# A change to a kernel

A Trainium2 kernel in raw Bass. Each change is traced through the code before it is run; then its result is given, and at the end why.

## The inputs

From the reference program:

~~~python
kernel_name = 'mk_gnn_resnorm_d4_gnn_r8_260f5a'
~~~

The reference program's inputs, by name, type and shape:

~~~text
x: float32 [1250, 512]
src: int32 [21250]
dst: int32 [21250]
edge_attr_4: float32 [21250, 4]
edge_attr_8: float32 [21250, 8]
L0_gnn_W_gat: float32 [512, 512]
L0_gnn_att_src: float32 [8, 64]
L0_gnn_att_dst: float32 [8, 64]
L0_gnn_gat_bias: float32 [512]
L0_gnn_bn_gamma: float32 [512]
L0_gnn_bn_beta: float32 [512]
L0_gnn_W_skip: float32 [512, 512]
L0_gnn_b_skip: float32 [512]
L1_gnn_W_up0: float32 [128, 128]
L1_gnn_W_up1: float32 [128, 128]
L1_gnn_W_mlp1: float32 [8, 64]
L1_gnn_W_mlp2: float32 [64, 64]
L1_gnn_W_mlp3: float32 [64, 64]
L1_gnn_W_mlp4: float32 [64, 512]
L1_gnn_W_out0: float32 [256, 128]
L1_gnn_W_out1: float32 [256, 128]
L2_gnn_W: float32 [512, 512]
L2_gnn_a: float32 [1024, 1]
L2_gnn_base_w: float32 [512, 512]
L2_gnn_spline_w: float32 [512, 512, 8]
L3_gnn_w: float32 [512, 1024]
~~~

## The kernel

This version passes the check below. Parts that the changes do not touch are left out, as marked.

~~~python
import numpy as np
import concourse.bass as bass
from concourse import mybir
from contextlib import ExitStack
N, D, E = 1250, 512, 21250
H, C = 8, 64
MUL, HID = 128, 64
NP, NB = 125, 10
KT = D // 128
EC = E // NP
GT = 4
GS = GT * 128
G = (E + NB * (GS - 1)) // GS
G += G % 2
RW = 16
R_DL, R_SRCF, R_SRCI, R_Y, R_F = 0, 1, 2, 4, 8
# ... lines 17 to 22 left out
NSPL = 8
STEP = 2.0 / 5
KAPPA = (1.0 / 6.0) ** (1.0 / 3.0)
# ... lines 26 to 42 left out
NSM = 17
# ... lines 44 to 51 stand in the diff
assert E + NDB * 127 <= NT * 128 and G % 4 == 0
assert NP * NB == N and NP * EC == E and ROUNDS * SB == EC and ROUNDS % 2 == 1
class Chain:
    def __init__(self, eng, sem):
        self.eng, self.sem, self.n, self.i, self.per, self.at = eng, sem, 0, None, 0, 0
    def link(self, ins):
        ins.then_inc(self.sem, 1)
        self.at += 1
        if self.i is None:
            self.n, self.at = self.n + self.at, 0
            self.eng.wait_ge(self.sem, self.n)
        else:
            self.eng.wait_ge(self.sem, self.i * self.per + (self.n + self.at))
    def trail(self, ins):
        ins.then_inc(self.sem, 1)
        self.at += 1
        self.eng.wait_ge(self.sem, (0 if self.i is None else self.i * self.per) + (self.n + self.at - 1))
    def enter(self, i, per):
        self.i, self.per, self.at = i, per, 0
    def leave(self, times):
        assert self.at == self.per, (self.at, self.per)
        self.n += times * self.per
        self.i, self.at = None, 0
def build(nc, a, out):
# ... lines 76 to 81 left out
    X = mybir.AxisListType.X
    ctx = ExitStack()
    with ctx:
        def sb(name, shape, dt=f32):
            return ctx.enter_context(nc.sbuf_tensor(name, shape, dt))
        def dram(name, shape, dt=f32):
            return nc.dram_tensor(name, shape, dt, kind="Internal").ap()
        def sem(name):
            return ctx.enter_context(nc.semaphore(name))
        recs = dram("recs", (128 * NT, RW))
        as_rows = dram("as_rows", (2 * H, N))
        uv_rows = dram("uv_rows", (2 * H, N))
        den_rows = dram("den_rows", (H, N))
        rec_rows = dram("rec_rows", (H, N))
        h3_rows = dram("h3_rows", (G // 2, 128, GS))
# ... lines 97 to 107 stand in the diff
        gcol = sb("gcol", [NDB, 1])
# ... lines 109 to 116 left out
        upper = sb("upper", [128, 128])
        ones = sb("ones", [128, 192])
# ... lines 119 to 123 left out
        outdeg, big, keep = (sb(name, [NP, NB]) for name in ("outdeg", "big", "keep"))
        btot, bend, bslot = (sb(name, [NP, NB]) for name in ("btot", "bend", "bslot"))
        bsel, bnode = sb("bsel", [NP, NB, MAXBIG]), sb("bnode", [NP, NB, MAXBIG])
        blist, bred = sb("blist", [NP, 2, 128]), sb("bred", [NP, 2, MAXBIG])
# ... lines 128 to 132 left out
        deg = sb("deg", [NP, NB])
        ARENA = 29550
        arena_at = -(-nc.sbuf_base // 32) * 32
        arena = sb("arena", [128, ARENA])
        def at(off, shape, dt=f32):
            size = int(np.prod(shape[1:]))
            words = size if dt in (f32, f32r, i32, u32) else (size + 1) // 2
            assert off + words <= ARENA
            v = arena[:shape[0], off:off + words]
            if dt != f32:
                v = v.bitcast(dt)
            if len(shape) == 3:
                v = v.rearrange("p (a b) -> p a b", a=shape[1])
            if len(shape) == 4:
                v = v.rearrange("p (a b c) -> p a b c", a=shape[1], b=shape[2])
            return v
        PS = ctx.enter_context(nc.psum_tensor("PS", [128, 8, 512], f32))
# ... lines 150 to 254 left out
        junk2 = at(18800, [NP, 2, N], bf16)
# ... lines 256 to 267 stand in the diff
        z_hi = nc.alloc_sbuf_tensor_at("z_hi", [128, NB, D], f32r, offset=arena_at + 4 * 18896)
        z_lo = nc.alloc_sbuf_tensor_at("z_lo", [128, NB, D], f32r, offset=cnt_at)
        big_z = nc.alloc_sbuf_tensor_at("big_z", [128, D], f32r, offset=cnt_at + 4 * NB * D)
        big_cnt = nc.alloc_sbuf_tensor_at("big_cnt", [128, N], f32r, offset=arena_at + 4 * 3072)
        big_row = cnt_all[:, 2 * (NB + 1) * D:2 * (NB + 1) * D + N]
        big_zrow = at(29020, [128, D])
        fin = at(2048, [NP, 2, D])
# ... lines 275 to 277 left out
        s_aggT_ok = sem("s_aggT_ok")
# ... lines 279 to 282 left out
        s_basis_ok = sem("s_basis_ok")
# ... lines 284 to 291 left out
        s_cols_cp = sem("s_cols_cp")
# ... lines 293 to 299 stand in the diff
        s_dve_chain = sem("s_dve_chain")
# ... lines 301 to 307 stand in the diff
        s_ft_cp = sem("s_ft_cp")
# ... lines 309 to 325 left out
        s_l2_agg = sem("s_l2_agg")
# ... lines 327 to 355 left out
        s_rows_cp = sem("s_rows_cp")
# ... lines 357 to 363 stand in the diff
        s_scattered0 = sem("s_scattered0")
        s_scattered1 = sem("s_scattered1")
        s_silu_ok = sem("s_silu_ok")
# ... lines 367 to 369 left out
        s_lane_ok = sem("s_lane_ok")
# ... lines 371 to 380 stand in the diff
        s_tpw_ps = sem("s_tpw_ps")
# ... lines 382 to 395 left out
        s_w0_in = sem("s_w0_in")
# ... lines 397 to 404 stand in the diff
        s_xt_cp = sem("s_xt_cp")
# ... lines 406 to 412 left out
        s_y2_cp = sem("s_y2_cp")
# ... lines 414 to 417 left out
        s_big_ok = sem("s_big_ok")
        s_big_ps = sem("s_big_ps")
        s_cntrow_out = sem("s_cntrow_out")
# ... lines 421 to 426 stand in the diff
        NCH = -(-NDG // DGB) * 4
# ... lines 428 to 453 left out
        mm_no = {key: k + 1 for k, key in enumerate(products_in_order())}
        silu_no = {key: k + 1 for k, key in enumerate(silus_in_order())}
# ... lines 456 to 458 left out
            return hid2_of[n // 2 % 2][:, n % 2, :]
# ... lines 460 to 467 stand in the diff
        def _(sp):
# ... lines 469 to 472 left out
            sp.dma_start(x_sb[:, HB:, :], a["x"].rearrange("(b p) n -> p b n", p=NP)[:, HB:, :]).then_inc(s_x_in1, 16)
# ... lines 474 to 483 left out
            sp.dma_start(w_skip, kview(a["L0_gnn_W_skip"])).then_inc(s_small_in, 16)
# ... lines 485 to 497 left out
            def load_row(h):
                sp.dma_start(as_b[:, h % 2, :], as_rows[h:h + 1, :].to_broadcast([NP, N])).then_inc(s_asb_in0, 16)
# ... lines 500 to 513 left out
            for q in range(2):
                sp.dma_start(UV[:, 1, q, :], uv_rows[1 + q * H:2 + q * H, :].to_broadcast([NP, N])).then_inc(s_uv_in1, 16)
# ... lines 516 to 526 left out
            sp.dma_start(w_o0, kview(a["L1_gnn_W_out0"])).then_inc(s_w1_in, 16)
            sp.dma_start(w_o1, kview(a["L1_gnn_W_out1"])).then_inc(s_w1_in, 16)
            sp.dma_start(w_l2, kview(a["L2_gnn_W"])).then_inc(s_wl2_in, 16)
            sp.dma_start(a2r[:], a["L2_gnn_a"].rearrange("(r p) k -> r (p k)", p=128)).then_inc(s_wl2_in, 16)
# ... lines 531 to 543 left out
            with sp.Fori(0, G // 4 - 1) as i:
                for par in range(2):
                    sp.wait_ge(s_gidx_ok, i * 2 + (par + 1))
                    load_recs(i * 2 + (par + 2), par)
# ... lines 548 to 577 stand in the diff
                sp.dma_start(z_rows[N + b * NP:N + (b + 1) * NP, :], z_lo[:NP, b, :].bitcast(f32)).then_inc(s_zrow_out, 16)
            for b in range(NB):
                sp.wait_ge(s_x_ok, 3 * NB + b + 1)
                sp.dma_start(out[b * NP:(b + 1) * NP, :], x_sb[:, b, :]).then_inc(s_out_done, 16)
            sp.wait_ge(s_out_done, 16 * NB)
        @block.gpsimd
        def _(pool):
# ... lines 585 to 595 left out
            for r in range(4):
# ... lines 597 to 602 stand in the diff
            pool.iota(iota2[:].rearrange("p (c t) -> p c t", t=2), pattern=[[1, NT], [0, 2]], base=0, channel_multiplier=0,
                      allow_small_or_imprecise_dtypes=True)
            pool.iota(cen[:], pattern=[[1, NSPL]], base=0, channel_multiplier=0, allow_small_or_imprecise_dtypes=True)
            pool.iota(node_no[:], pattern=[[NP, NB]], base=0, channel_multiplier=1, allow_small_or_imprecise_dtypes=True)
            pool.wait_ge(s_const0, 1)
            pool.affine_select(out=upper[:], in_=upper[:], compare_op=ALU.is_gt, fill=0.0, base=0,
# ... lines 609 to 627 left out
            with pool.Fori(0, H // 2 - 1) as i:
                pool.wait_ge(s_head_free, i * 2 + 4)
                pool.nop(nofuse=True)
                for q in range(2):
                    pool.dma_start(den_rows[bass.ds(i * 2 + q, 1), :], drow[q * C:q * C + 1, :]).then_inc(s_den_io, 16)
                pool.wait_ge(s_den_io, i * 96 + 32)
                pool.nop(nofuse=True)
                pool.dma_start(dcol[:], den_rows[bass.ds(i * 2, 2), :].rearrange("h (p j) -> p h j", p=NP)).then_inc(s_den_io, 16)
                pool.wait_ge(s_rrow_ok, i + 1)
                pool.nop(nofuse=True)
                pool.dma_start(rec_rows[bass.ds(i * 2, 2), :].rearrange("h (p j) -> p h j", p=NP), rcol[:]).then_inc(s_den_io, 16)
# ... lines 639 to 656 left out
            pool.dma_start(rrow[0:C, :], rec_rows[H - 2:H - 1, :].to_broadcast([C, N])).then_inc(s_den_io, 16)
# ... lines 658 to 680 left out
            pool.wait_ge(s_big_ok, 3)
            pool.wait_ge(s_cntrow_out, 16)
            pool.nop(nofuse=True)
            pool.indirect_dma_start(out=big_row, out_offset=None, in_=cnt_rows,
                                    in_offset=bass.IndirectOffsetOnAxis(bidx_c[:, 0:1], 0)).then_inc(s_bigrow_in, 16)
# ... lines 686 to 690 left out
        def _(pe):
# ... lines 692 to 1008 left out
            def scat(m, n):
                pe.wait_ge(s_prod_ok, n + (TP + 1))
                pe.wait_ge(s_sel_ok, n + (2 * TP + 1))
                s, bank = m % 4, out_bank[m % 4]
# ... lines 1013 to 1103 left out
            for hf in range(2):
                pe.wait_ge(s_uv2_in, 6 + 4 * (hf + 1))
                for k in range(NB):
                    pe.wait_ge(s_p2_ok, hf * NB + k + 1)
                    for f in range(2):
                        ins = agg_part(x_feat(k, f), 4 * hf + 2 * f, k, hf * HB * NP, (hf + 1) * HB * NP)
                        if k == NB - 1:
                            ins.then_inc(s_l2_agg, 1)
            def column_sums():
# ... lines 1113 to 1117 left out
                ins.then_inc(s_l2_agg, 1)
# ... lines 1119 to 1123 left out
            ins.then_inc(s_l2_agg, 1)
            pe.wait_ge(s_psum_ok, NB)
# ... lines 1126 to 1166 stand in the diff
                    pe.wait_ge(s_xt_cp, 3 * NB + b - 1)
# ... lines 1168 to 1188 stand in the diff
                    ins = t.matmul(PS[:NP, ZB[c % len(ZB)], :], xT3[:, k, c * NP:(c + 1) * NP], w_near[:, k, :],
# ... lines 1190 to 1193 left out
            def self_part(b):
                if b >= len(SB4):
                    pe.wait_ge(s_y3_cp, b - len(SB4) + 1)
# ... lines 1197 to 1199 left out
            def near_part(b):
                if b >= 2:
                    pe.wait_ge(s_y3_cp, b - 1)
                for k in range(NB):
                    if b == 0:
                        pe.wait_ge(s_p3_ok, k + 1)
                    for z, first in ((z_hi, k == 0), (z_lo, False)):
                        t.matmul(PS[:NP, 3 * (b % 2), :], cnt50[:NP, k, b * NP:(b + 1) * NP], z[:NP, k, :], start=first, stop=False)
            def gathered_part(b):
                if b == 0:
# ... lines 1210 to 1220 stand in the diff
                    self_part(len(SB4) - 1)
                gathered_part(b)
                if b >= 1 and b + len(SB4) - 1 < NB:
                    self_part(b + len(SB4) - 1)
        @block.scalar
        def _(act):
            A = nc.scalar.activation
            act.dma_start(x_sb[:, 0:HB, :], a["x"].rearrange("(b p) n -> p b n", p=NP)[:, 0:HB, :]).then_inc(s_x_in, 16)
            act.dma_start(w_gat, kview(a["L0_gnn_W_gat"])).then_inc(s_w0_in, 16)
            def ln_sqrt(layer, b):
                act.wait_ge(s_ln_var, (layer - 1) * NB + b + 1)
                A(rstd[:, b:b + 1], mv[:, b, 1:2], ACT.Sqrt, bias=epsc[:NP, :]).then_inc(s_ln_sd, 1)
# ... lines 1233 to 1278 left out
            def quad_out(q, bank):
                n0, n1 = q * 512, min(N, (q + 1) * 512)
                act.wait_ge(s_r4_ps, q + 1)
                A(rows4[:, n0:n1], PS[:NP, bank, 0:n1 - n0], ACT.Copy).then_inc(s_r4_cp, 1)
# ... lines 1283 to 1309 left out
            for n in range(NPAIR):
# ... lines 1311 to 1314 left out
                b, part = (n - SKIP0) // (2 * (KT + 1)), (n - SKIP0) % (2 * (KT + 1))
# ... lines 1316 to 1436 left out
            def xup_out(b):
# ... lines 1438 to 1440 left out
                A(xup_st[:, b % 2, :], PS[:NP, 2 + b % 2, :], ACT.Copy, scale=float(MUL) ** -0.5).then_inc(s_xup_cp, 1)
# ... lines 1442 to 1451 left out
            A(w_o0[:, 1, :], w_o0[:, 1, :], ACT.Copy, scale=3.0 ** -0.5).then_inc(s_wo_ok, 1)
            def scaled_onehots(m, par, n, n4, group):
# ... lines 1454 to 1456 left out
                if m % 4 == 0:
                    act.wait_ge(s_sel_ok, n + (2 * TP))
                    for q in range(4):
                        ins = A(eq4[:, m // 4, q * DB:(q + 1) * DB], iota_dst[:, 0:DB], ACT.Abs,
                                bias=gslot[:, par, (m + q) * RW + R_DL:(m + q) * RW + R_DL + 1])
                    ins.then_inc(s_eq_ok, 1)
                    act.wait_ge(s_eq_ok, n4 + n4 - 1)
                    A(eq4[:, m // 4, :], eq4[:, m // 4, :], ACT.Relu, scale=-1.0, bias=1.0).then_inc(s_eq_ok, 1)
                    act.wait_ge(s_eq_ok, n4 + n4)
                act.wait_ge(s_scat_done, n + 1)
                for y in range(4):
                    ins = A(sel4[:, s, y * DB:(y + 1) * DB], eq4[:, m // 4, s * DB:(s + 1) * DB], ACT.Copy,
                            scale=gslot[:, par, c + R_Y + y:c + R_Y + y + 1])
# ... lines 1470 to 1503 left out
            HW = HB * NP
# ... lines 1505 to 1511 left out
            for u in range(2 * NB):
# ... lines 1513 to 1515 left out
                A(e2[:, u % 2, :], t2[:, u % 2, :], ACT.Exp, bias=c2[:, 0, u % NB:u % NB + 1]).then_inc(s_e2_ok, 1)
                if u == 2:
                    half_rows(1)
            for hf in range(2):
                for f in range(2):
                    b0 = 4 * hf + 2 * f
                    act.wait_ge(s_l2_agg, 2 * hf + f + 1)
                    A(aggT[:, f, hf * HW:(hf + 1) * HW], PS[:, b0:b0 + 2, :].rearrange("p a n -> p (a n)")[:, 0:HW], ACT.Copy)\
# ... lines 1524 to 1549 stand in the diff
            def kept_counts(k):
                A(cnt50[:NP, k, :], cnt_s[:, k, :], ACT.Copy, scale=keep[:, k:k + 1]).then_inc(s_p3_ok, 1)
# ... lines 1552 to 1560 left out
            for b in range(NB):
                x3_in(b)
                for c in ((HB,), (HB + 1, HB + 2), (HB + 3, HB + 4))[b] if b < 3 else ():
                    ln_sqrt(3, c)
# ... lines 1565 to 1571 stand in the diff
                if b >= 1:
# ... lines 1573 to 1583 left out
        def _(dve):
            v = nc.vector
            ch = Chain(dve, s_dve_chain)
# ... lines 1587 to 1601 left out
            v.tensor_tensor(tot_e[:, 1:NDB], cum_e[:, 1:NDB, EC - 1], cum_e[:, 0:NDB - 1, EC - 1], ALU.subtract).then_inc(s_tot_ok, 1)
# ... lines 1603 to 1653 left out
            v.tensor_tensor(tot[:, 1:NBK], cum_k[:, 1:NBK, EC - 1], cum_k[:, 0:NBK - 1, EC - 1], ALU.subtract).then_inc(s_tot_ok, 1)
# ... lines 1655 to 1861 left out
            def bn_factors(k0, k1, part):
                scl, shf, bias = scl1[:, k0:k1], shf1[:, k0:k1], bnp[:, 0, k0:k1]
# ... lines 1864 to 1888 left out
            def ln_stats(b):
                link(v.bn_stats(bst[:, b, :], x_sb[:, b, :]))
                v.bn_aggr(mv[:, b, :], bst[:, b, :]).then_inc(s_ln_var, 1)
            def layernorm(layer, add, had=0):
                n0 = (layer - 1) * NB
                for b in range(NB + 1):
# ... lines 1895 to 1897 left out
                    if b >= 1:
                        dve.wait_ge(s_ln_sd, n0 + b)
                        link(v.reciprocal(rstd[:, b - 1:b], rstd[:, b - 1:b]))
                        v.tensor_scalar(x_sb[:, b - 1, :], x_sb[:, b - 1, :], mv[:, b - 1, 0:1], rstd[:, b - 1:b],
                                        ALU.subtract, ALU.mult).then_inc(s_x_ok, 1)
                dve.wait_ge(s_x_ok, n0 + NB)
            def add1(b):
                dve.wait_ge(s_o_ps, b + 1)
                v.tensor_tensor(x_sb[:, b, :], x_sb[:, b, :], PS[:NP, 6 + b % 2, :], ALU.add).then_inc(s_o_cp, 1)
# ... lines 1907 to 1915 left out
            dve.sem_inc(s_prod_ok, TP)
            dve.sem_inc(s_scat_done, 4)
            dve.sem_inc(s_sel_ok, 2 * TP)
            dve.sem_inc(s_gsum_ok, 4)
# ... lines 1920 to 1931 left out
            def vector_products(j):
                xg, w, pr = of_pair(j)
                v.tensor_tensor(pr[:, :, :, 1:4, :], w[:, :, :, 1, :].unsqueeze(3).to_broadcast([128, 2, 2, 3, MUL]),
                                xg[:, :, 1:4, :].unsqueeze(2).to_broadcast([128, 2, 2, 3, MUL]), ALU.mult).then_inc(s_prod_ok, 2)
# ... lines 1936 to 1956 left out
            dve.sem_inc(s_acc_done, 1)
            oscale = SILU2 * HID ** -0.5 * (2 * MUL) ** -0.5 / 10.0
            def add2(b):
                dve.wait_ge(s_y1_ps, b + 1)
                v.scalar_tensor_tensor(x_sb[:, b, 0:MUL], PS[:NP, 4 + b % 2, 0:MUL], oscale, x_sb[:, b, 0:MUL], ALU.mult, ALU.add)
                xv = x_sb[:, b, MUL:D].rearrange("p (u m) -> p m u", m=3)
# ... lines 1963 to 1968 left out
            HW = HB * NP
            mt2 = at(27000, [NP, NB])
            def half_terms(hf):
# ... lines 1972 to 1981 left out
                v.tensor_tensor(uv[:, bs, 0], sc[:, bs, 0], mt2[:, bs], ALU.subtract)
                link(v.scalar_tensor_tensor(uv[:, bs, 1], sc[:, bs, 0], SLOPE, mt2[:, bs], ALU.mult, ALU.subtract))
                dve.sem_inc(s_uv2_ok, 1)
            half_terms(0)
# ... lines 1986 to 1992 stand in the diff
                    dve.wait_ge(s_psum_ok, j - 1)
# ... lines 1994 to 2008 left out
            dve.wait_ge(s_l2_agg, 5)
# ... lines 2010 to 2013 left out
# ... lines 2014 to 2070 stand in the diff
                link(v.tensor_copy(btot[:], PS[:NP, 0, 16:16 + NB]))
                link(v.tensor_tensor_scan(bend[:], ones[:NP, :NB], btot[:], 0.0, ALU.mult, ALU.add))
                link(v.tensor_tensor(bslot[:], bend[:], btot[:], ALU.subtract))
                link(v.tensor_tensor(bslot[:], bslot[:], PS[:NP, 0, 0:NB], ALU.add))
                link(v.tensor_tensor(bsel[:], bslot[:].unsqueeze(2).to_broadcast([NP, NB, MAXBIG]),
                                     iota_dst[:NP, 0:MAXBIG].unsqueeze(1).to_broadcast([NP, NB, MAXBIG]), ALU.is_equal))
                link(v.tensor_tensor(bsel[:], bsel[:], big[:].unsqueeze(2).to_broadcast([NP, NB, MAXBIG]), ALU.mult))
                link(v.tensor_tensor(bnode[:], bsel[:], node_no[:].unsqueeze(2).to_broadcast([NP, NB, MAXBIG]), ALU.mult))
                v.tensor_reduce(bred[:, 0, :], bnode[:].rearrange("p k r -> p r k"), X, ALU.add)
                link(v.tensor_reduce(bred[:, 1, :], bsel[:].rearrange("p k r -> p r k"), X, ALU.add))
                v.tensor_copy(blist[:].rearrange("p q (g r) -> p q g r", g=4)[:, :, :, 0:MAXBIG],
                              bred[:].unsqueeze(2).to_broadcast([NP, 2, 4, MAXBIG])).then_inc(s_big_ok, 1)
            def index_big():
                dve.wait_ge(s_big_ps, 2)
                v.tensor_copy(bidx_c[:], PS[:, 0, 32:33])
                for g in range(4):
                    r = slice(32 * g, 32 * g + 32)
                    v.tensor_scalar(bidx_z[r], PS[r, 0, 32:33], float(N * (g % 2)), None, ALU.add)
                v.tensor_copy(bvalid[:], PS[:, 0, 33:34]).then_inc(s_big_ok, 1)
            def rows_big():
                dve.wait_ge(s_bigrow_in, 16)
                dve.wait_ge(s_big_ok, 3)
                v.tensor_scalar(big_row[0:64], big_row[0:64], 0x7F80, None, ALU.bitwise_and)
                link(v.tensor_scalar(big_row[64:128], big_row[64:128], 0x7F, None, ALU.bitwise_and))
                v.tensor_scalar(big_cnt[:], big_row, bvalid[:], None, ALU.mult).then_inc(s_big_ok, 1)
# ... lines 2096 to 2124 stand in the diff
_INS = ("x", "src", "dst", "edge_attr_4", "edge_attr_8", "L0_gnn_W_gat", "L0_gnn_att_src", "L0_gnn_att_dst",
# ... lines 2126 to 2150 left out
~~~

## The check

Each version is built for the chip and then run in the instruction-level simulator with its race detector on. The run must end, and the outputs must be finite and agree with the reference within bounds. A version can fail by a data race, a semaphore race, a deadlock, NaN or inf, wrong values, a read of memory that it has not written, or a refusal by the build. The simulator fills memory that was never written with NaN and refuses most reads of bytes that still belong to an earlier tile.

## Change 1, to the kernel above

~~~diff
--- before.py
+++ after.py
@@ -44,8 +44,11 @@
 AHEAD = 3
 EXACT = 4096
 MAXBIG = 8
-ZB = (3, 4, 5, 6, 7, 0)
+ZB = (7, 3, 4, 5, 6)
 SB4 = (1, 2, 7, 6)
+SUBS = 2 * (NSPL + 1)
+HD = D // 2
+PAIR_BANKS = ((7, 0, 1), (3, 4, 5))
 assert E // (EXACT + 1) <= MAXBIG
 assert NB % WR == 0 and G % 4 == 0
 HB = NB // 2
@@ -97,11 +100,11 @@
         xup = dram("xup", (N, D))
         cnt_rows = dram("cnt_rows", (N, N), u16)
         z_rows = dram("z_rows", (2 * N, D))
+        t_rows = dram("t_rows", (SUBS, 128, 4 * HD))
         x_sb = sb("x_sb", [NP, NB, D])
         cnt_at = -(-nc.sbuf_base // 32) * 32
         cnt_all = sb("cnt_d", [128, NB * SPAN], u16)
         cnt_d = cnt_all[:NP, :]
-        base_w = cnt_all[:, 0:2 * KT * D].bitcast(f32)
         cnt_s = sb("cnt_s", [NP, NB, N], u16)
         gld = sb("gld", [128, 2, TP * RW])
         gpk = sb("gpk", [1, 2, G // 2], i32)
@@ -256,12 +259,14 @@
         aggT = at(16600, [128, KT, N])
         rden2 = at(21700, [128, N])
         Psum = at(25500, [NP, N])
-        w_sp = at(12500, [128, 2, KT * D])
-        basis_at = [at(o, [128, KT * HB * NP]) for o in (27000, 5000)]
-        silu_at = (basis_at[0], at(7500, [128, KT * HB * NP]))
-        sv, sa, sbb, sa2, sb2 = (at(o, [128, KT * HB * NP]) for o in (10000, 0, 2500, 21600, 24100))
+        w_sp = tuple(at(o, [128, 8 * HD]) for o in (12500, 14548, 22952))
+        basis = tuple(at(o, [128, 2, HB * NP]) for o in (25000, 26250, 27500))
+        sums = tuple(cnt_all[:, o:o + 16 * NP].bitcast(f32).rearrange("p (s b n) -> p s b n", s=4, b=2) for o in (0, 16 * NP))
+        sv, sa, sbb, sb2 = (at(o, [128, 2, HB * NP]) for o in (0, 1250, 2500, 6250))
+        sa2 = (at(3750, [128, 2, HB * NP]), at(5000, [128, 2, HB * NP]))
+        part = cnt_all[:NP, 32 * NP:32 * NP + 8 * HD].bitcast(f32).rearrange("p (s n) -> p s n", s=4)
         cen = sb("cen", [128, NSPL])
-        cslot = sb("cslot", [128, 2])
+        knee = sb("knee", [128, 2])
         w_self = at(0, [128, KT, D])
         w_near = at(16848, [128, KT, D])
         cnt50 = nc.alloc_sbuf_tensor_at("cnt50", [128, NB, N], f32r, offset=arena_at + 4 * 4328)
@@ -293,7 +298,6 @@
         s_cols_ps = sem("s_cols_ps")
         s_const0 = sem("s_const0")
         s_consts = sem("s_consts")
-        s_cslot_ok = sem("s_cslot_ok")
         s_dst_in = sem("s_dst_in")
         s_den_io = sem("s_den_io")
         s_den_ps = sem("s_den_ps")
@@ -301,7 +305,6 @@
         s_e2_ok = sem("s_e2_ok")
         s_e_ok = sem("s_e_ok")
         s_empty_ok = sem("s_empty_ok")
-        s_fin_ok = sem("s_fin_ok")
         s_h3_out2 = sem("s_h3_out2")
         s_h3_end = sem("s_h3_end")
         s_h3_out3 = sem("s_h3_out3")
@@ -357,7 +360,6 @@
         s_rows_out = sem("s_rows_out")
         s_rows_ps = sem("s_rows_ps")
         s_rrow_ok = sem("s_rrow_ok")
-        s_sa_ok = sem("s_sa_ok")
         s_scat_done = sem("s_scat_done")
         s_eq_ok = sem("s_eq_ok")
         s_sel_ok = sem("s_sel_ok")
@@ -371,10 +373,8 @@
         s_lane_cp = sem("s_lane_cp")
         s_wt_ps = sem("s_wt_ps")
         s_sp_free = sem("s_sp_free")
-        s_sq2_ok = sem("s_sq2_ok")
         s_st_ok = sem("s_st_ok")
         s_st_ps = sem("s_st_ps")
-        s_sv_ok = sem("s_sv_ok")
         s_t2_ok = sem("s_t2_ok")
         s_t_ok = sem("s_t_ok")
         s_tot_ok = sem("s_tot_ok")
@@ -397,8 +397,6 @@
         s_wl2_in = sem("s_wl2_in")
         s_small_in = sem("s_small_in")
         s_r4_cp = sem("s_r4_cp")
-        s_wsp_in0 = sem("s_wsp_in0")
-        s_wsp_in1 = sem("s_wsp_in1")
         s_x_in = sem("s_x_in")
         s_x_in1 = sem("s_x_in1")
         s_x_ok = sem("s_x_ok")
@@ -421,6 +419,13 @@
         s_zrow_out = sem("s_zrow_out")
         s_bigrow_in = sem("s_bigrow_in")
         s_z_ps = sem("s_z_ps")
+        s_cube_ok = sem("s_cube_ok")
+        s_evac = sem("s_evac")
+        s_pairs_done = sem("s_pairs_done")
+        s_wsp_in = sem("s_wsp_in")
+        s_tw_in = sem("s_tw_in")
+        s_tw_out = sem("s_tw_out")
+        s_terms_ok = sem("s_terms_ok")
         s_gath = [sem(f"s_gath{k}") for k in range(2 * GT)]
         s_h3_out = [s_h3_out0, s_h3_out1, s_h3_out2, s_h3_out3]
         block = ctx.enter_context(nc.Block())
@@ -460,8 +465,8 @@
         def kview(w):
             return w.rearrange("(k p) n -> p k n", p=128)
         DEN_IO = 96 * (H // 2 - 1)
-        def y2_bank(half, b):
-            return (b + 6 + 5 * half) % 8
+        def w_part(g, i):
+            return w_sp[g % 3][:, i * HD:(i + 1) * HD]
         def bass_row(v, p):
             return v.rearrange("(a n) -> a n", a=1).to_broadcast([p, v.shape[0]])
         @block.sync
@@ -548,30 +553,39 @@
                     sp.wait_ge(s_tpw_ps, i * (2 * TP) + TP * (par + 1))
                     load_h3(i * 2 + (par + 2), par)
             sp.wait_ge(s_p2_ok, 2 * NB)
-            spl = a["spline_wT"].rearrange("q (k p) n -> q p k n", p=128)
-            def spline_weights(q, slot):
-                sp.dma_start(w_sp[:, slot, :].rearrange("p (k n) -> p k n", k=KT),
-                             spl[bass.ds(q, 1), :, :, :].rearrange("q p k n -> (q p) k n"))\
-                  .then_inc(s_wsp_in0 if slot == 0 else s_wsp_in1, 16)
-            spline_weights(0, 1)
+            spl = a["spline_wT"].rearrange("q (c k p) n -> q k p c n", c=2, k=2)
+            bas = a["base_wT"].rearrange("(c k p) n -> k p c n", c=2, k=2)
+            def spline_weights(g):
+                q, kk = g % SUBS // 2 - 1, g % 2
+                if g >= 1:
+                    sp.wait_ge(s_wsp_in, 16 * g)
+                sp.dma_start(w_sp[g % 3][:, 0:4 * HD].rearrange("p (c n) -> p c n", c=2), bas[kk] if q < 0 else spl[q, kk])\
+                  .then_inc(s_wsp_in, 16)
+            for g in range(3):
+                spline_weights(g)
             sp.wait_ge(s_psum_ok, NB)
-            sp.dma_start(base_w.rearrange("p (k n) -> p k n", k=KT), kview(a["base_wT"])).then_inc(s_wl2_in, 16)
-            spline_weights(1, 0)
             sp.dma_start(cnt_rows.rearrange("(b p) n -> p b n", p=NP), cnt_s[:]).then_inc(s_cntrow_out, 16)
-            with sp.Fori(0, NSPL // 2 - 1) as i:
-                for par in range(2):
-                    sp.wait_ge(s_sp_free, i * 2 + (par + 3))
-                    spline_weights(i * 2 + (par + 2), 1 - par)
-            with sp.Fori(0, NSPL // 2) as i:
-                for par in range(2):
-                    sp.wait_ge(s_sp_free, i * 2 + (NSPL + par + 1))
-                    spline_weights(i * 2 + par, 1 - par)
+            for g in range(2 * SUBS):
+                if g < SUBS:
+                    if g >= 1:
+                        sp.wait_ge(s_tw_out, 16 * g)
+                    sp.wait_ge(s_basis_ok, g + 1)
+                    sp.dma_start(t_rows[g], w_sp[g % 3][:, 4 * HD:]).then_inc(s_tw_out, 16)
+                n = g + 3
+                if n < 2 * SUBS:
+                    sp.wait_ge(s_sp_free, g + 1)
+                    spline_weights(n)
+                    if n >= SUBS:
+                        sp.wait_ge(s_tw_out, 16 * min(SUBS, n - 2))
+                        if n > SUBS:
+                            sp.wait_ge(s_tw_in, 16 * (n - SUBS))
+                        sp.dma_start(w_sp[n % 3][:, 4 * HD:], t_rows[n - SUBS]).then_inc(s_tw_in, 16)
             wl3 = a["w_l3T"].rearrange("(q k p) n -> q p k n", p=128, q=2)
-            sp.wait_ge(s_silu_ok, 3)
-            sp.wait_ge(s_sv_ok, 2 * NSPL)
+            sp.wait_ge(s_silu_ok, 4)
+            sp.wait_ge(s_terms_ok, 5 * 4 * NSPL - 4)
             sp.dma_start(w_near, wl3[1]).then_inc(s_wl2_in, 16)
-            sp.wait_ge(s_basis_ok, 2 * NSPL)
-            sp.wait_ge(s_wl2_in, 64)
+            sp.wait_ge(s_basis_ok, 2 * SUBS)
+            sp.wait_ge(s_wl2_in, 48)
             sp.dma_start(w_self, wl3[0]).then_inc(s_wl2_in, 16)
             for b in range(NB):
                 sp.wait_ge(s_zlo_ok, b + 1)
@@ -597,6 +611,8 @@
                 pool.memset(w64[:, r:r + 1], float(64 ** r))
             for r in range(WP):
                 pool.memset(w32[:, r:r + 1], float(32 ** r))
+            pool.memset(knee[:, 0:1], 2 * KAPPA)
+            pool.memset(knee[:, 1:2], KAPPA)
             pool.memset(gidx[:], 0).then_inc(s_const0, 1)
             pool.iota(iota_src[:], pattern=[[1, N]], base=0, channel_multiplier=0, allow_small_or_imprecise_dtypes=True)
             pool.iota(iota_dst[:], pattern=[[1, NP]], base=0, channel_multiplier=0, allow_small_or_imprecise_dtypes=True)
@@ -1126,41 +1142,55 @@
             for k in range(NB):
                 ins = agg_part(x_feat(k, 3), 3, k)
             ins.then_inc(s_l2_agg, 1)
-            def spline_product(half, b, k, lhs, w, first):
-                return t.matmul(PS[:NP, y2_bank(half, b), :], lhs[:, (k * HB + b) * NP:(k * HB + b + 1) * NP],
-                                w[:, k * D:(k + 1) * D], start=(first and k == 0), stop=False, skip_group_check=True)
-            def spline_step(half, i, par):
-                slot = 1 - par
-                pe.wait_ge(s_wsp_in0 if slot == 0 else s_wsp_in1, i * 16 + 16 * (4 * half + 1))
-                pe.wait_ge(s_basis_ok, i * 2 + (NSPL * half + par + 1))
-                for b in range(HB):
-                    for k in range(KT):
-                        ins = spline_product(half, b, k, basis_at[slot], w_sp[:, slot, :], False)
+            def pair_products(g, j):
+                h, s = divmod(g, SUBS)
+                if s == 0 and h == 0 and j == 1:
+                    pe.wait_ge(s_aggT_ok, KT + 1)
+                if s == 0 and h == 1:
+                    pe.wait_ge(s_evac, 4 * (j + 1))
+                bt, st = basis[g % 3].rearrange("p c (b n) -> p c b n", b=HB), sums[g % 2]
+                b23, b45, b16 = PAIR_BANKS[j]
+                for m, (lhs, w, bank, c) in enumerate((
+                        (bt[:, 0, 2 * j, :], 0, b16, 0), (bt[:, 1, 2 * j, :], 2, b23, 0), (st[:, 3, j, :], 3, b23, 1),
+                        (bt[:, 1, 2 * j + 1, :], 7, b45, 0), (st[:, 0, j, :], 4, b45, 1),
+                        (st[:, 1, j, :], 5, b16, 1), (st[:, 2, j, :], 6, 2, j))):
+                    if m == 6 and j == 1 and s == SUBS - 2:
+                        pe.wait_ge(s_evac, 8 * h + 1)
+                    if m == 6 and j == 0 and s == 0 and h == 1:
+                        pe.wait_ge(s_evac, 5)
+                    ins = t.matmul(PS[:NP, bank, c * HD:(c + 1) * HD], lhs, w_part(g, w), start=(s == 0), stop=(s == SUBS - 1),
+                                   skip_group_check=True)
+                ins.then_inc(s_pairs_done, 1)
+            def single_products(g):
+                s = g % SUBS
+                if g == SUBS:
+                    pe.wait_ge(s_y2_cp, HB)
+                for c in range(2):
+                    ins = t.matmul(PS[:NP, 6, :], basis[g % 3][:, c, 2 * 2 * NP:HB * NP], w_sp[g % 3][:, c * D:(c + 1) * D],
+                                   start=(s == 0 and c == 0), stop=(s == SUBS - 1 and c == 1), skip_group_check=True)
                 ins.then_inc(s_sp_free, 1)
-            pe.wait_ge(s_wl2_in, 48)
-            pe.wait_ge(s_silu_ok, 1)
-            for k in range(KT):
-                if k == KT - 1:
-                    pe.wait_ge(s_silu_ok, 2)
-                for b in range(HB):
-                    ins = spline_product(0, b, k, silu_at[0], base_w, True)
-            ins.then_inc(s_sp_free, 1)
-            with pe.Fori(0, NSPL // 2) as i:
-                for par in range(2):
-                    spline_step(0, i, par)
-            pe.wait_ge(s_silu_ok, 3)
-            for b in range(HB):
-                if b == 3:
-                    pe.wait_ge(s_y2_cp, 2)
-                for k in range(KT):
-                    spline_product(1, b, k, silu_at[1], base_w, True)
-            for i in range(NSPL // 2):
-                for par in range(2):
-                    spline_step(1, i, par)
-                    if 2 * i + par == NSPL - 2:
-                        pe.wait_ge(s_big_ok, 1)
-                        t.matmul(PS[:NP, 0, 0:NB], upper[:NP, :NP], big[:], start=True, stop=True)
-                        t.matmul(PS[:NP, 0, 16:16 + NB], ones[:NP, 0:NP], big[:], start=True, stop=True).then_inc(s_big_ps, 1)
+            def ready(g):
+                pe.wait_ge(s_wsp_in, 16 * (g + 1))
+                if g >= SUBS:
+                    pe.wait_ge(s_tw_in, 16 * (g - SUBS + 1))
+                pe.wait_ge(s_basis_ok, g + 1)
+            for h in range(2):
+                for g in range(h * SUBS, (h + 1) * SUBS - 2):
+                    ready(g)
+                    if g == 0:
+                        single_products(g)
+                    for j in range(2):
+                        pair_products(g, j)
+                    if g > 0:
+                        single_products(g)
+                last = range((h + 1) * SUBS - 2, (h + 1) * SUBS)
+                for j in range(2):
+                    for g in last:
+                        if j == 0:
+                            ready(g)
+                        pair_products(g, j)
+                for g in last:
+                    single_products(g)
             def x3_transposes(b):
                 pe.wait_ge(s_x_ok, 2 * NB + b + 1)
                 if b >= 2:
@@ -1168,21 +1198,26 @@
                 for k in range(KT):
                     ins = t.transpose(PS[:, 1 + b % 2, k * 128:k * 128 + NP], x_sb[:, b, k * 128:(k + 1) * 128], ident[:NP, :NP])
                 ins.then_inc(s_xt_ps, 1)
+            pe.wait_ge(s_evac, 8 + 5)
             x3_transposes(0)
             x3_transposes(1)
-            pe.wait_ge(s_big_ok, 2)
-            for q in range(2):
-                ins = t.matmul(PS[:, 0, 32 + q:33 + q], blist[:, q, :], ones[:NP, 0:1],
-                               start=True, stop=True)
-            ins.then_inc(s_big_ps, 1)
+            pe.wait_ge(s_big_ok, 1)
+            t.matmul(PS[:NP, 0, 0:NB], upper[:NP, :NP], big[:], start=True, stop=True)
+            t.matmul(PS[:NP, 0, 16:16 + NB], ones[:NP, 0:NP], big[:], start=True, stop=True).then_inc(s_big_ps, 1)
             for c in range(NB):
                 pe.wait_ge(s_xt_cp, 3 * NB + c + 1)
                 if c == 0:
-                    pe.wait_ge(s_wl2_in, 64)
-                if c < HB:
-                    pe.wait_ge(s_y2_cp, HB + c + 1)
+                    pe.wait_ge(s_wl2_in, 48)
+                if c == 1:
+                    pe.wait_ge(s_evac, 16)
+                if c == HB - 1:
+                    pe.wait_ge(s_y2_cp, NB)
                 if c == HB:
-                    pe.wait_ge(s_big_ok, 3)
+                    pe.wait_ge(s_big_ok, 2)
+                    for q in range(2):
+                        ins = t.matmul(PS[:, 0, 32 + q:33 + q], blist[:, q, :], ones[:NP, 0:1],
+                                       start=True, stop=True)
+                    ins.then_inc(s_big_ps, 1)
                 if c >= len(ZB):
                     pe.wait_ge(s_zlo_ok, c - len(ZB) + 1)
                 for k in range(KT):
@@ -1210,11 +1245,12 @@
                     pe.wait_ge(s_big_ok, 4)
                     pe.wait_ge(s_z_cp, NB + 1)
                 t.matmul(PS[:NP, 3 * (b % 2), :], big_cnt[:, b * NP:(b + 1) * NP], big_z[:], start=False, stop=True).then_inc(s_y3_ps, 1)
-            pe.wait_ge(s_wl2_in, 80)
+            pe.wait_ge(s_wl2_in, 64)
             pe.wait_ge(s_zlo_ok, HB + 1)
             for b in range(len(SB4) - 1):
                 self_part(b)
             pe.wait_ge(s_zlo_ok, NB)
+            pe.wait_ge(s_big_ok, 3)
             for b in range(NB):
                 near_part(b)
                 if b == 0:
@@ -1524,26 +1560,36 @@
                         .then_inc(s_l2_cp, 1)
             act.wait_ge(s_l2_agg, 6)
             A(aggT[:, 2, :], PS[:, 0:3, :].rearrange("p a n -> p (a n)")[:, 0:N], ACT.Copy).then_inc(s_l2_cp, 1)
-            def as3(v):
-                return v.rearrange("p (k n) -> p k n", k=KT)
-            for half in range(2):
-                av = aggT[:, :, half * HW:(half + 1) * HW]
-                if half == 0:
-                    act.wait_ge(s_aggT_ok, KT - 1)
-                    A(as3(silu_at[0])[:, 0:KT - 1, :], av[:, 0:KT - 1, :], ACT.Silu).then_inc(s_silu_ok, 1)
-                    act.wait_ge(s_aggT_ok, KT)
-                    A(as3(silu_at[0])[:, KT - 1, :], av[:, KT - 1, :], ACT.Silu).then_inc(s_silu_ok, 1)
-                else:
-                    act.wait_ge(s_aggT_ok, KT + 1)
-                    A(as3(silu_at[1]), av, ACT.Silu).then_inc(s_silu_ok, 1)
-                with act.Fori(0, NSPL // 2) as i:
-                    for par in range(2):
-                        act.wait_ge(s_cslot_ok, i * 2 + (8 * half + par + 1))
-                        A(as3(sv), av, ACT.Abs, scale=KAPPA / STEP, bias=cslot[:, par:par + 1]).then_inc(s_sv_ok, 1)
-                        act.wait_ge(s_sa_ok, i * 4 + (16 * half + 2 * par + 1))
-                        A(sa2, sa, ACT.Square).then_inc(s_sq2_ok, 1)
-                        act.wait_ge(s_sa_ok, i * 4 + (16 * half + 2 * par + 2))
-                        A(sb2, sbb, ACT.Square).then_inc(s_sq2_ok, 1)
+            def spline_terms(g):
+                h, s = divmod(g, SUBS)
+                av = aggT[:, s % 2:KT:2, h * HW:(h + 1) * HW]
+                if s < 2:
+                    act.wait_ge(s_aggT_ok, KT + 1 if h else KT - 1 + s)
+                    if g >= 3:
+                        act.wait_ge(s_sp_free, g - 2)
+                    A(basis[g % 3], av, ACT.Silu).then_inc(s_silu_ok, 1)
+                    return
+                n = g - 2 * (h + 1)
+                if n == 0:
+                    act.wait_ge(s_l2_agg, 7)
+                A(sv, av, ACT.Abs, scale=KAPPA / STEP, bias=cen[:, s // 2 - 1:s // 2]).then_inc(s_terms_ok, 1)
+                act.wait_ge(s_terms_ok, 5 * n + 1)
+                if n >= 1:
+                    act.wait_ge(s_cube_ok, 3 * n - 2)
+                A(sa, sv, ACT.Relu, scale=-1.0, bias=knee[:, 0:1]).then_inc(s_terms_ok, 1)
+                if n >= 1:
+                    act.wait_ge(s_cube_ok, 3 * n - 1)
+                A(sbb, sv, ACT.Relu, scale=-1.0, bias=knee[:, 1:2]).then_inc(s_terms_ok, 1)
+                act.wait_ge(s_terms_ok, 5 * n + 2)
+                if n >= 2:
+                    act.wait_ge(s_cube_ok, 3 * n - 3)
+                A(sa2[n % 2], sa, ACT.Square).then_inc(s_terms_ok, 1)
+                act.wait_ge(s_terms_ok, 5 * n + 3)
+                if n >= 1:
+                    act.wait_ge(s_cube_ok, 3 * n)
+                A(sb2, sbb, ACT.Square).then_inc(s_terms_ok, 1)
+            for g in range(2 * SUBS):
+                spline_terms(g)
             def z_out(b):
                 act.wait_ge(s_z_ps, b + 1)
                 A(z_hi[:NP, b, :], PS[:NP, ZB[b % len(ZB)], :], ACT.Copy).then_inc(s_z_cp, 1)
@@ -1565,7 +1611,7 @@
                 if b >= 1:
                     z_out(b - 1)
                 if b == 3:
-                    act.wait_ge(s_sp_free, 2 + 2 * NSPL)
+                    act.wait_ge(s_sp_free, 2 * SUBS)
                     act.wait_ge(s_big_ok, 1)
                 if b >= 3:
                     kept_counts(b - 3)
@@ -1986,7 +2032,6 @@
             v.tensor_scalar(c8[:, 0, :], sc[:, :, 1], 1.0 - SLOPE, None, ALU.mult)
             link(v.tensor_scalar(c2[:, 0, :], sc[:, :, 1], SLOPE, None, ALU.mult))
             half_terms(1)
-            dve.sem_inc(s_sp_free, 1)
             def add_tile(j):
                 dve.wait_ge(s_p2_ok, NB + j + 1)
                 if j >= 2:
@@ -2014,57 +2059,104 @@
             for f in range(KT - 1):
                 dve.wait_ge(s_l2_cp, f + 3)
                 v.tensor_tensor(aggT[:, f, :], aggT[:, f, :], rden2, ALU.mult).then_inc(s_aggT_ok, 1)
+            def weight_sums(g):
+                dve.wait_ge(s_wsp_in, 16 * (g + 1))
+                if g >= 3:
+                    dve.wait_ge(s_tw_out, 16 * (g - 2))
+                b11, b12, b21, b22, t1, t2w, t3, t4 = (w_part(g, i) for i in range(8))
+                link(v.tensor_tensor(t1, b12, b11, ALU.subtract))
+                ch.trail(v.tensor_tensor(t2w, b22, t1, ALU.subtract))
+                link(v.tensor_tensor(t3, b22, b12, ALU.subtract))
+                v.tensor_tensor(t4, b21, t2w, ALU.subtract)
+            def node_sums(g):
+                h, s = divmod(g, SUBS)
+                if s < 2:
+                    dve.wait_ge(s_silu_ok, 2 * h + s + 1)
+                if g >= 2:
+                    dve.wait_ge(s_pairs_done, 2 * (g - 1) + (1 if s == 0 else 0))
+                bt, st = basis[g % 3].rearrange("p c (b n) -> p c b n", b=HB), sums[g % 2]
+                a11, a12, a21, a22 = (bt[:, c, r:r + 3:2, :] for r, c in ((0, 0), (0, 1), (1, 0), (1, 1)))
+                link(v.tensor_tensor(st[:, 0], a21, a22, ALU.add))
+                ch.trail(v.tensor_tensor(st[:, 1], st[:, 0], a11, ALU.subtract))
+                link(v.tensor_tensor(st[:, 2], a11, a21, ALU.subtract))
+                v.tensor_tensor(st[:, 3], a12, st[:, 1], ALU.subtract).then_inc(s_basis_ok, 1)
+            def basis_step(g):
+                n = g - 2 * (g // SUBS + 1)
+                dve.wait_ge(s_terms_ok, 5 * n + 4)
+                v.tensor_tensor(sa2[n % 2], sa2[n % 2], sa, ALU.mult).then_inc(s_cube_ok, 1)
+                dve.wait_ge(s_terms_ok, 5 * n + 5)
+                v.tensor_tensor(sb2, sb2, sbb, ALU.mult).then_inc(s_cube_ok, 1)
+                dve.wait_ge(s_cube_ok, 3 * n + 2)
+                if g >= 3:
+                    dve.wait_ge(s_sp_free, g - 2)
+                v.scalar_tensor_tensor(basis[g % 3], sb2, -4.0, sa2[n % 2], ALU.mult, ALU.add).then_inc(s_cube_ok, 1)
+            def spline_step(g):
+                if g % SUBS >= 2:
+                    basis_step(g)
+                if 3 <= g < SUBS:
+                    weight_sums(g)
+                if g % SUBS >= 2:
+                    dve.wait_ge(s_cube_ok, 3 * (g - 2 * (g // SUBS + 1) + 1))
+                node_sums(g)
+            def add_pair(h, j):
+                b, e = h * HB + 2 * j, 8 * h + 4 * j
+                b23, b45, b16 = PAIR_BANKS[j]
+                u1, u2, u3, u4 = (part[:, i, :] for i in range(4))
+                p1, p6, p7 = PS[:NP, b16, 0:HD], PS[:NP, b16, HD:D], PS[:NP, 2, j * HD:(j + 1) * HD]
+                dve.wait_ge(s_pairs_done, 2 * SUBS * (h + 1) - 2 + 2 * j)
+                link(v.tensor_copy(u1, p1))
+                link(v.tensor_tensor(u2, u1, p6, ALU.add))
+                v.tensor_tensor(u3, u2, p7, ALU.add).then_inc(s_evac, 1)
+                v.tensor_tensor(x_sb[:, b, 0:HD], x_sb[:, b, 0:HD], u1, ALU.add).then_inc(s_evac, 1)
+                v.tensor_tensor(u4, u2, PS[:NP, b45, HD:D], ALU.add)
+                v.tensor_tensor(x_sb[:, b + 1, :], x_sb[:, b + 1, :], PS[:NP, b45, :], ALU.add).then_inc(s_evac, 1)
+                dve.wait_ge(s_evac, e + 2)
+                v.tensor_tensor(x_sb[:, b, :], x_sb[:, b, :], PS[:NP, b23, :], ALU.add).then_inc(s_evac, 1)
+                dve.wait_ge(s_evac, e + 4)
+                v.tensor_tensor(x_sb[:, b, HD:D], x_sb[:, b, HD:D], u4, ALU.add).then_inc(s_y2_cp, 1)
+                xv = x_sb[:, b + 1, :].rearrange("p (c n) -> p c n", c=2)
+                v.tensor_tensor(xv, xv, u3.unsqueeze(1).to_broadcast([NP, 2, HD]), ALU.add).then_inc(s_y2_cp, 1)
+            def add_single(h):
+                b = h * HB + HB - 1
+                dve.wait_ge(s_sp_free, SUBS * (h + 1))
+                v.tensor_tensor(x_sb[:, b, :], x_sb[:, b, :], PS[:NP, 6, :], ALU.add).then_inc(s_y2_cp, 1)
+            for g in range(3):
+                weight_sums(g)
+            node_sums(0)
             dve.wait_ge(s_l2_agg, 7)
             for half in range(2):
                 cols = slice(half * HB * NP, (half + 1) * HB * NP)
                 v.tensor_tensor(aggT[:, KT - 1, cols], PS[:, 3:6, :].rearrange("p a n -> p (a n)")[:, cols],
                                 rden2[:, cols], ALU.mult).then_inc(s_aggT_ok, 1)
-            dve.wait_ge(s_aggT_ok, KT + 1)
-            def basis_step(half, i, par):
-                slot = 1 - par
-                v.tensor_copy(cslot[:, par:par + 1], cen[:, bass.ds(i * 2 + par, 1)]).then_inc(s_cslot_ok, 1)
-                dve.wait_ge(s_sv_ok, i * 2 + (8 * half + par + 1))
-                v.tensor_scalar(sa, sv, 2 * KAPPA, 2 * KAPPA, ALU.min, ALU.subtract).then_inc(s_sa_ok, 1)
-                v.tensor_scalar(sbb, sv, KAPPA, KAPPA, ALU.min, ALU.subtract).then_inc(s_sa_ok, 1)
-                dve.wait_ge(s_sq2_ok, i * 4 + (16 * half + 2 * par + 1))
-                link(v.tensor_tensor(sa2, sa2, sa, ALU.mult))
-                dve.wait_ge(s_sq2_ok, i * 4 + (16 * half + 2 * par + 2))
-                link(v.tensor_tensor(sb2, sb2, sbb, ALU.mult))
-                dve.wait_ge(s_sp_free, i * 2 + (8 * half + par + 1))
-                v.scalar_tensor_tensor(basis_at[slot], sb2, 4.0, sa2, ALU.mult, ALU.subtract).then_inc(s_basis_ok, 1)
-            def add3(b):
-                v.tensor_tensor(x_sb[:, b, :], x_sb[:, b, :], PS[:NP, y2_bank(b // HB, b % HB), :], ALU.add).then_inc(s_y2_cp, 1)
             def scale3(b):
                 dve.wait_ge(s_ln_sd, 2 * NB + b + 1)
                 link(v.reciprocal(rstd[:, b:b + 1], rstd[:, b:b + 1]))
                 v.tensor_scalar(x_sb[:, b, :], x_sb[:, b, :], mv[:, b, 0:1], rstd[:, b:b + 1],
                                 ALU.subtract, ALU.mult).then_inc(s_x_ok, 1)
-            with dve.Fori(0, NSPL // 2) as i:
-                ch.enter(i, 4)
-                for par in range(2):
-                    basis_step(0, i, par)
-            ch.leave(NSPL // 2)
-            for i in range(NSPL // 2):
-                for par in range(2):
-                    basis_step(1, i, par)
-                    n = 2 * i + par
-                    if 1 <= n <= HB:
-                        ks = slice(2 * (n - 1), 2 * n)
-                        ins = v.tensor_reduce(outdeg[:, ks], cnt_s[:, ks, :], X, ALU.add)
-                        if n == HB:
-                            link(ins)
-                            v.tensor_scalar(keep[:], outdeg[:], float(EXACT), None, ALU.is_le)
-                            v.tensor_scalar(big[:], outdeg[:], float(EXACT), None, ALU.is_gt).then_inc(s_big_ok, 1)
-                    if i == 0 and par == 0:
-                        dve.wait_ge(s_sp_free, NSPL + 2)
-                        for b in range(HB):
-                            add3(b)
-            dve.wait_ge(s_y2_cp, HB)
-            for b in range(HB + 1):
-                if b < HB:
-                    ln_stats(b)
-                if b >= 1:
-                    scale3(b - 1)
+            for g in range(1, SUBS):
+                spline_step(g)
+            add_pair(0, 0)
+            node_sums(SUBS)
+            add_pair(0, 1)
+            node_sums(SUBS + 1)
+            add_single(0)
+            for g in range(SUBS + 2, 2 * SUBS - 1):
+                spline_step(g)
+                m = g - SUBS - 2
+                if m == 0:
+                    dve.wait_ge(s_y2_cp, HB)
+                if m < HB:
+                    ln_stats(m)
+                else:
+                    k = m - HB
+                    ins = v.tensor_reduce(outdeg[:, k:k + 1], cnt_s[:, k:k + 1, :], X, ALU.add)
+            link(ins)
+            v.tensor_scalar(keep[:], outdeg[:], float(EXACT), None, ALU.is_le)
+            v.tensor_scalar(big[:], outdeg[:], float(EXACT), None, ALU.is_gt).then_inc(s_big_ok, 1)
+            basis_step(2 * SUBS - 1)
+            for b in range(HB):
+                scale3(b)
+            node_sums(2 * SUBS - 1)
             def list_big():
                 dve.wait_ge(s_big_ps, 1)
                 v.memset(blist[:], 0.0)
@@ -2096,29 +2188,29 @@
             def z_low(b):
                 dve.wait_ge(s_z_cp, b + 1)
                 v.tensor_tensor(z_lo[:NP, b, :], PS[:NP, ZB[b % len(ZB)], :], z_hi[:NP, b, :], ALU.subtract).then_inc(s_zlo_ok, 1)
-            list_big()
-            dve.wait_ge(s_sp_free, 2 * NSPL + 2)
-            for b in range(HB, NB + 1):
-                if b < NB:
-                    add3(b)
+            for j in range(2):
+                add_pair(1, j)
+                for b in range(HB + 2 * j, HB + 2 * j + 2):
                     dve.wait_ge(s_y2_cp, b + 1)
                     ln_stats(b)
-                if b > HB:
-                    scale3(b - 1)
+            add_single(1)
+            dve.wait_ge(s_y2_cp, NB)
+            ln_stats(NB - 1)
+            for b in range(HB, NB):
+                scale3(b)
             dve.wait_ge(s_x_ok, 3 * NB)
-            index_big()
+            list_big()
             link(v.tensor_scalar(deg[:], deg[:], 1.0, None, ALU.max))
             link(v.reciprocal(deg[:], deg[:]))
+            index_big()
             for b in range(NB):
                 if b == NB - 3:
                     rows_big()
                 z_low(b)
             def add4(b):
                 dve.wait_ge(s_y3_ps, b + 1)
-                v.tensor_scalar(fin[:, b % 2, :], PS[:NP, 3 * (b % 2), :], deg[:, b:b + 1], None, ALU.mult).then_inc(s_fin_ok, 1)
-                dve.wait_ge(s_fin_ok, 2 * b + 1)
-                v.tensor_tensor(fin[:, b % 2, :], fin[:, b % 2, :], PS[:NP, SB4[b % len(SB4)], :], ALU.add).then_inc(s_fin_ok, 1)
-                dve.wait_ge(s_fin_ok, 2 * b + 2)
+                link(v.tensor_scalar(fin[:, b % 2, :], PS[:NP, 3 * (b % 2), :], deg[:, b:b + 1], None, ALU.mult))
+                link(v.tensor_tensor(fin[:, b % 2, :], fin[:, b % 2, :], PS[:NP, SB4[b % len(SB4)], :], ALU.add))
                 v.scalar_tensor_tensor(x_sb[:, b, :], fin[:, b % 2, :], 0.0, x_sb[:, b, :], ALU.max, ALU.add).then_inc(s_y3_cp, 1)
                 dve.wait_ge(s_y3_cp, b + 1)
             layernorm(4, add4)
~~~

### Trace

1. Hunks, in order.
   - Constants: `ZB`, `SUBS` = 18, `HD` = 256, `PAIR_BANKS`.
   - Storage: DRAM `t_rows`; `base_w` removed; `w_sp`, `basis`, `sums`, `sv`, `sa`, `sbb`, `sa2`, `sb2`, `part`, `knee`.
   - Semaphores: five removed by name plus two `s_wsp_in*`; seven added.
   - SP: weight loads, `t_rows` traffic, `w_near` and `w_self` waits.
   - Pool: two `knee` memsets.
   - PE: `pair_products`, `single_products`, new waits before the transposes and z products, count products moved.
   - ACT: `spline_terms`.
   - DVE: `weight_sums`, `node_sums`, `basis_step`, `add_pair`, `add_single`, reordered layernorm, `add4` on links.

2. Arena words. `w_sp` spans 12500..14548, 14548..16596 and 22952..25000; `aggT` is 16600..21600, `rden2` 21700..22950, `basis` 25000..28750. The five term buffers fill 0..7500 and `ARENA` is 29550. Nothing live together overlaps. `basis` overlays `Psum`, but the first Silu waits `s_aggT_ok` 3, which follows `s_l2_agg` 5, after the column sums. What sat at 12500..16596 and 22952..25000 before `s_p2_ok` 2*NB is in lines left out.

3. `sums` (u16 0..4000) and `part` (4000..6048) lie under `z_lo`. Does `z_lo` overwrite a live one? DVE has passed `s_y2_cp` 10 and PE's last pair products precede `s_z_ps`. Closed.

4. Weight ring. `spline_weights(g)` for g ≥ 3 follows `s_sp_free` g-2. `weight_sums(3)` waits `s_wsp_in` 64 and `s_tw_out` 16, so `t_rows[0]` has been written. For n=18, SP at g=15 has `s_sp_free` 16 and `s_tw_out` 256, and reads `t_rows[0]` back. PE's `ready(18)` waits `s_tw_in` 16. At n=35 the waits are `s_tw_out` 288 and `s_tw_in` 272. Each DMA on a shared semaphore is issued only after the previous full count. Closed.

5. Term counts. For n=1, `sa` waits `s_cube_ok` 1 and `sbb` waits 2, the two DVE reads of n=0; `sb2` waits 3. `sa2[0]` at n=2 waits 3. At n=31 the Abs is increment 156, equal to `5 * 4 * NSPL - 4`, so `w_near` lands after the last `aggT` read. The sign of the basis is kept: the old 4·(−b³) − (−a³) equals a³ − 4b³. Closed.

6. Can the half change deadlock? PE order at the end of half 0 is (16,0), (17,0), (16,1), (17,1), then the singles. `add_pair(0, 0)` needs `s_pairs_done` 34, met after (17,0). The bank 2 product in (16,1) needs `s_evac` 1, which follows that read of bank 2. `node_sums(18)` needs 35, met after (16,1). `add_pair(0, 1)` needs 36. Pair (18,0) needs evac 4, then 5 for bank 2; (18,1) needs 8. Single 18 needs `s_y2_cp` 5, given by `add_single(0)` after `s_sp_free` 18. No cycle, and no bank is read by DVE while PE writes it.

7. End of half 1. The transposes into banks 1 and 2 wait `s_evac` 13: bank 1 is emptied by 12 and bank 2 by 13. z tile 0 uses bank 7; tile 1 waits 16 for banks 3, 4, 5; tile 4 waits `s_y2_cp` 10 for bank 6. `list_big` and `index_big` meet `s_big_ps` 1 and 2 without needing a later z tile. Closed.

8. Algebra. Row chunk is 2c+k, matched by `aggT[:, s % 2:KT:2, ...]`. With S1..S4 in `st` and `t4 = b21 - t2w`, the seven products and u1..u4 give the four blocks, the sign of `t4` matching an addition in the third. Each DVE operation has at most one PSUM input. `trail` leaves its own result pending, but the next `link` waits for it before the dependent operation. Closed.

9. Do half-bank groups survive each other's start? The line is `start=(s == 0), stop=(s == SUBS - 1)` on `PS[:NP, bank, c * HD:(c + 1) * HD]`. HD is 256 fp32, 1 KiB, so c=0 and c=1 share one 2 KiB bank. The Trainium skill's PSUM page states that a matmul with `first_mm` clears the written bits over the whole bank in its quadrants, leaving data, and that the next matmul without it overwrites where the bit is clear.

10. By hand for g=0, j=0. m=1 starts bank 7 columns 0..255 with the product a12·b21. m=2 starts bank 7 columns 256..511 and so clears the bits of columns 0..255. m=3 and m=4 do the same to bank 0. m=0 and m=5 do it to bank 1, and in bank 2 the j=1 product clears the bits of the j=0 half. Single products are safe, since both write all 512 columns and only c=0 starts.

11. For g=1, `start` is False. m=1 finds columns 0..255 of bank 7 clear and overwrites: the s=0 product is lost. m=2 finds its bits set and adds. From g=2 on both halves add. At s=17 every c=0 half holds sub-steps 1..17 only, while c=1 halves hold 0..17. The same happens in banks 3, 4, 5 for j=1, and again at g=18. Could `skip_group_check=True` rescue it? By its name it silences a check and alters no flag; nothing shown restores a bit.

12. Size of the loss. s=0 is the Silu base term with base weights of feature chunks 0 and 2. The missing a11·b11 also enters u2, u3 and u4, where it should cancel against the term in `p6`, so four of every five node tiles are wrong in both halves. The result is finite and then goes through layernorm and layer 4. Any damping there is not enough to count on against bounds that are not printed.

13. Forecast. Waits and bank ownership hold where printed, so no hang or race is met first. The overwrite in steps 9 to 11 occurs on every schedule and raises no error, so finite wrong outputs are expected. What remains uncertain is how loose the bounds are.

Verdict before the run: it gives wrong values (chance of passing: 13 in 100).

### Result

The version failed with a data race.

~~~text
RaceCondition: Single-core race (core 0)
WRITE(arena) without proper synchronization with prior op READ(arena) which is PE instruction #3962, but this WRITE is only synchronized with PE instructions through #3954. The current op is SDMA packets on HWDGE queue of SP (qSPDynamicHW) engines 0,1,2,3,4,5,6,7,8,9,10,11,12,13,14,15 (#163 on engine 0).
Prior Instruction I-4321 :  PE Matmult wait:S[s_aggT_ok]>=5 out=[dt.float32@PS_set+2560:[[4096, 125], [1, 256]]] in=[dt.float32@arena_set+12500:[[29550, 128], [1, 256]], dt.float32@arena_set+25250:[[29550, 128], [1, 125]]] start_tensor_calc=True stop_tensor_calc=False tile_size=(128, 128) tile_position=(0, 0) 
Current Instruction I-300 :  SP DMACopy wait:S[s_wsp_in]>=48 out=[dt.float32@arena_set+12500:[[29550, 128], [512, 2], [1, 512]]] in=[dt.float32@in_spline_wT_set+65536:[[512, 128], [131072, 2], [1, 512]]] queue=qSPDynamicHW mode=Copy oob_is_err=True cce_op=AluOpType.bypass single_packet=False ant_dge_precooked=True  update:S[s_wsp_in]+=16
~~~

## Trying a fix

The message sets PE read #3962 of `w_sp[0]` (arena 12500, out bank 5, so m=0 of `pair_products(0, 1)`) against SP's DMA for n=3, synchronized with PE only through #3954. For g=0 alone `single_products` precedes both pairs, and its `s_sp_free` increment ends at #3954; the seven pair products 3955 to 3961 follow, then #3962. So `sp.wait_ge(s_sp_free, g + 1)` no longer means that the slot is free. SP must also count `s_pairs_done`; this keeps the early single products. DVE's `basis_step(3)` is already covered by `node_sums(2)`, which waited for 2. Separately, steps 9 to 11 hold: in `pair_products` the c=1 start clears the c=0 bits, so only c=0, issued first in every bank, should start.

~~~diff
--- before.py
+++ after.py
@@ -575,4 +575,5 @@
                 if n < 2 * SUBS:
                     sp.wait_ge(s_sp_free, g + 1)
+                    sp.wait_ge(s_pairs_done, 2 * (g + 1))
                     spline_weights(n)
                     if n >= SUBS:
@@ -1159,5 +1160,5 @@
                     if m == 6 and j == 0 and s == 0 and h == 1:
                         pe.wait_ge(s_evac, 5)
-                    ins = t.matmul(PS[:NP, bank, c * HD:(c + 1) * HD], lhs, w_part(g, w), start=(s == 0), stop=(s == SUBS - 1),
+                    ins = t.matmul(PS[:NP, bank, c * HD:(c + 1) * HD], lhs, w_part(g, w), start=(s == 0 and c == 0), stop=(s == SUBS - 1),
                                    skip_group_check=True)
                 ins.then_inc(s_pairs_done, 1)
~~~

Count 2 of `s_pairs_done` covers both pairs of g=0, and later counts, 34 at g=16 and 36 at g=17, are reached before the matching `s_sp_free`, so no new cycle arises. Each c=1 half now overwrites on cleared bits and then adds. The risks are a simulator that clears only the written columns, which would leave stale sums in c=1, and a further race in the late reuse of the arena that the first message hid. Chance of passing: 64 in 100.

The patched version passed the check.

The run confirms that both edits together give a build that passes with no race and with values in bounds; the patched version was not run on a chip. The added wait cures the race, and for g above 0 it is already implied by `s_sp_free`. The early single products stay; only the load for n = 3 gains an order that `s_sp_free` did not give. No run tested the `start` edit alone, so its need is not proven by a run.

## Why change 1 failed

The rule that decides the case is that the write which reuses a slot must be ordered after every earlier read of that slot. It comes from the code and the message. The wait on `s_pairs_done` supplies that order, since the Trainium skill's TensorE page says that matmuls complete in program order.

Before the change, `spline_step` put its `s_sp_free` increment on the last matmul of the b and k loops, so nothing read the slot after it. On a chip, PE can sit at the `s_aggT_ok` wait while the DMA replaces the weights, so harm is real (not run).

The trace in hindsight. Step 4 went wrong. It wrote "`spline_weights(g)` for g ≥ 3 follows `s_sp_free` g-2" and closed the ring, assuming that each increment follows the last reader of its slot. It never placed the increment among PE's calls for g = 0. The printed branch `if g == 0:` with `single_products(g)` stands above the pair loop and would have shown it. Step 6 walked only the ends of the halves, and step 13's "no hang or race is met first" inherited the gap.

Steps 9 to 11 name a second fault, which the code and the PSUM page support. The race stopped the failing run first, so wrong values were not shown. The patched version lacks that fault: it starts only the c = 0 product, the first in each shared bank. Whether this fault alone breaks the bounds is not run.

To carry over. When a DMA refills a buffer slot, list every reader of the slot and check that the DMA's waits, taken together, order it after each of them. A release increment that comes before a read does not cover that read; here another wait covers it. Look above all at a first-trip branch that reorders the calls.
